# A change to a kernel

A Trainium2 kernel in raw Bass for eight cores. Each change is traced through the code before it is run; then its result is given, and at the end why.

## The inputs

From the reference program:

~~~python
kernel_name = 'mk_seq_postln_d1_jaxref_1024_518ee9'
def setup_inputs(seed: int = 0):
    np.random.seed(seed)
    _w = jnp.asarray
    def _L0_attn_setup():
        import jax, jax.numpy as jnp
        import numpy as np
        GAMMA = 0.9
        SCALE_BASE = 512.0
        def _xpos(x, downscale=False):
            B, L, D = x.shape
            half = D // 2
            scale_vec = (jnp.arange(0, D, 2, dtype=jnp.float32) + 0.4 * D) / (1.4 * D)
            power = jnp.arange(L, dtype=jnp.float32) / SCALE_BASE
            scale = scale_vec[None, :] ** power[:, None]
            if downscale:
                scale = 1.0 / scale
            inv_freq = 1.0 / 10000.0 ** (jnp.arange(half, dtype=jnp.float32) / half)
            sinusoid = jnp.arange(L, dtype=jnp.float32)[:, None] * inv_freq[None, :]
            sin = jnp.repeat(jnp.sin(sinusoid) * scale, 2, axis=-1)
            cos = jnp.repeat(jnp.cos(sinusoid) * scale, 2, axis=-1)
            x_even = x[..., 0::2]
            x_odd = x[..., 1::2]
            rot = jnp.stack((-x_odd, x_even), axis=-1).reshape(x.shape)
            return x * cos + rot * sin
        def _get_D(seq_len):
            n = jnp.arange(seq_len, dtype=jnp.float32)[:, None]
            m = jnp.arange(seq_len, dtype=jnp.float32)[None, :]
            D = GAMMA ** jnp.abs(n - m)
            return D
        key = jax.random.key(seed)
        k1, k2, k3, k4 = jax.random.split(key, 4)
        B, L, H, Dh = (8, 2048, 1024, 1024)
        X = jax.random.normal(k1, (B, L, H), dtype=jnp.float32)
        W_Q = jax.random.normal(k2, (H, Dh), dtype=jnp.float32) / H
        W_K = jax.random.normal(k3, (H, Dh), dtype=jnp.float32) / H
        W_V = jax.random.normal(k4, (H, Dh), dtype=jnp.float32) / H
        return {'X': X, 'W_Q': W_Q, 'W_K': W_K, 'W_V': W_V}
    _L0_attn_in = _L0_attn_setup()
    def _L0_ffn_setup():
        import jax, jax.numpy as jnp
        import numpy as np
        D_MODEL = 1024
        D_FF = 4096
        NUM_EXPERTS = 8
        TOP_K = 2
        BATCH = 4
        SEQ = 2048
        key = jax.random.key(seed)
        ks = jax.random.split(key, 8)
        s = 0.02
        x = jax.random.normal(ks[0], (BATCH, SEQ, D_MODEL), dtype=jnp.float32)
        router_w = jax.random.normal(ks[1], (D_MODEL, NUM_EXPERTS), dtype=jnp.float32) * s
        router_b = jnp.zeros((NUM_EXPERTS,), dtype=jnp.float32)
        W1 = jax.random.normal(ks[2], (NUM_EXPERTS, D_MODEL, D_FF), dtype=jnp.float32) * s
        b1 = jnp.zeros((NUM_EXPERTS, D_FF), dtype=jnp.float32)
        W2 = jax.random.normal(ks[3], (NUM_EXPERTS, D_FF, D_MODEL), dtype=jnp.float32) * s
        b2 = jnp.zeros((NUM_EXPERTS, D_MODEL), dtype=jnp.float32)
        return {'x': x, 'router_w': router_w, 'router_b': router_b, 'W1': W1, 'b1': b1, 'W2': W2, 'b2': b2}
    _L0_ffn_in = _L0_ffn_setup()
    _d = {
        "L0_attn_X": _L0_attn_in["X"],
        "L0_attn_W_Q": _L0_attn_in["W_Q"],
        "L0_attn_W_K": _L0_attn_in["W_K"],
        "L0_attn_W_V": _L0_attn_in["W_V"],
        "L0_ffn_router_w": _L0_ffn_in["router_w"],
        "L0_ffn_router_b": _L0_ffn_in["router_b"],
        "L0_ffn_W1": _L0_ffn_in["W1"],
        "L0_ffn_b1": _L0_ffn_in["b1"],
        "L0_ffn_W2": _L0_ffn_in["W2"],
        "L0_ffn_b2": _L0_ffn_in["b2"],
    }
    _x0 = _d["L0_attn_X"]
    _d["L0_attn_X"] = jax.random.normal(jax.random.fold_in(jax.random.key(seed), 1), (8, 4096, 1024), dtype=_x0.dtype)
    del _x0
    return _d
~~~

## The kernel

This version passes the check below. Parts that the changes do not touch are left out, as marked.

~~~python
import contextlib
import numpy as np
import ml_dtypes
import concourse.bass as bass
import concourse.mybir as mybir
from concourse.bass_utils import run_bass_kernel_spmd
F32 = mybir.dt.float32
BF16 = mybir.dt.bfloat16
I32 = mybir.dt.int32
U32 = mybir.dt.uint32
AF = mybir.ActivationFunctionType
ALU = mybir.AluOpType
AX = mybir.AxisListType.X
L = 4096
D = 1024
DC = 8
TC = 32
NQ = 32
DFF = 4096
FC = 32
NE = 8
BAND = 384
GW = 2 * BAND + 128
TT = 256
NTILE = 2 * L // TT + NE - 1
SEG = L
NSLOT = NE * SEG + TT
FAR = 1048576.0
K_IOTA, K_THR, K_TILE, K_BASE, K_COL, K_TOK, K_ONE = 0, 8, 23, 62, 70, 72, 104
K_ALL = 112
GAMMA = 0.9
EPS = 1e-5
def _constants():
# ... lines 34 to 58 left out
    perm = np.concatenate([np.arange(0, D, 2), np.arange(1, D, 2)])
    return cq, sq, ck, sk, g, small, consts, empty, perm
def win_chunks(t):
    return max(0, t - BAND // 128), min(TC, t + 1 + BAND // 128)
# ... lines 63 to 65 left out
    def up(self):
        self.n += 1
        return self.n
def build():
# ... lines 70 to 78 stand in the diff
    sk_d = nc.dram_tensor("sk", [512, L], F32, kind="ExternalInput").ap()
    g_d = nc.dram_tensor("gband", [128, GW], F32, kind="ExternalInput").ap()
    sm_d = nc.dram_tensor("small", [128, 384], BF16, kind="ExternalInput").ap()
    k_d = nc.dram_tensor("consts", [128, K_ALL], F32, kind="ExternalInput").ap()
    empty_d = nc.dram_tensor("empty", [NSLOT, 4], I32, kind="ExternalInput").ap()
    rw_d = nc.dram_tensor("rw", [D, NE], F32, kind="ExternalInput").ap()
    rbb_d = nc.dram_tensor("rbb", [128, NE], F32, kind="ExternalInput").ap()
    wf_d = [nc.dram_tensor(f"wf{j}", [NE * 128, 8192], F32, kind="ExternalInput").ap() for j in range(8)]
# ... lines 87 to 91 left out
    slot_d = nc.dram_tensor("slot_s", [NSLOT, 4], I32, kind="Internal").ap()
# ... lines 93 to 97 left out
        def sb(self, name, shape, dtype):
            self.off = (self.off + 31) & ~31
            t = nc.alloc_sbuf_tensor_at(name, shape, dtype, offset=self.off)
            self.off += int(np.prod(shape[1:])) * (2 if dtype == BF16 else 4)
            assert self.off <= SB_LIMIT, (name, self.off)
            return t
    P = Bump(SB_BASE)
    sm_s = P.sb("sm_s", [128, 384], BF16)
    id_s, below_s, every_s = sm_s[:, 0:128], sm_s[:, 128:256], sm_s[:, 256:384]
    k_s = P.sb("k_s", [128, K_ALL], F32)
    rbb_s = P.sb("rbb_s", [128, NE], F32)
# ... lines 109 to 111 left out
    s1_s = P.sb("s1_s", [128, 16], F32)
    zq_s = P.sb("zq_s", [128, 4], F32)
    mq_s = P.sb("mq_s", [128, 4], F32)
    dq_s = P.sb("dq_s", [128, 4], F32)
    eq_s = P.sb("eq_s", [128, 4], F32)
# ... lines 117 to 141 left out
    sl_s = [P.sb(f"sl{i}", [128, 8], I32) for i in range(5)]
    b1_s = [P.sb(f"b1{i}", [128, FC], F32) for i in range(2)]
    persist_end = P.off
    A = Bump(persist_end)
    kt_s = [A.sb(f"kt{c}", [128, L], BF16) for c in range(DC)]
# ... lines 147 to 172 stand in the diff
    assert Z.off == kv_end
    xg_s = [Z.sb(f"xg{i}", [128, 2 * D], BF16) for i in range(2)]
    ag_s = Z.sb("ag_s", [128, 2 * D], F32)
    h_s = Z.sb("h_s", [128, FC * TT], BF16)
    xT_s = [Z.sb(f"xT{i}", [128, DC * TT], BF16) for i in range(2)]
# ... lines 178 to 180 left out
    psA = nc.alloc_psum_tensor("psA", [128, 1024], F32)
    psA2 = nc.alloc_psum_tensor("psA2", [128, 1024], F32)
    psB = nc.alloc_psum_tensor("psB", [128, 1024], F32)
    psT = nc.alloc_psum_tensor("psT", [128, 1024], BF16)
    psC = nc.alloc_psum_tensor("psC", [128, 512], F32)
    stack = contextlib.ExitStack()
    sem = lambda name: stack.enter_context(nc.semaphore(name))
    with stack:
# ... lines 189 to 196 stand in the diff
        k_ps = sem("k_ps")
        v_ps = sem("v_ps")
        kf_cp = sem("kf_cp")
        v_cp = sem("v_cp")
        k_rot = sem("k_rot")
        dve = sem("dve")
        act = sem("act")
        xq_ld = [sem(f"xq_ld{i}") for i in range(2)]
# ... lines 205 to 212 stand in the diff
        exp_done = sem("exp_done")
        dq_done = sem("dq_done")
        eq_done = sem("eq_done")
        pb_done = sem("pb_done")
        pt_ps = sem("pt_ps")
        pt_cp = sem("pt_cp")
        pv_ps = sem("pv_ps")
        v1_add = sem("v1_add")
# ... lines 221 to 223 left out
        x2k_done = sem("x2k_done")
        x2_ps = sem("x2_ps")
        x2t_cp = sem("x2t_cp")
        x2k_wr = [sem(f"x2k_wr{i}") for i in range(2)]
        sum_wr = [sem(f"sum_wr{i}") for i in range(2)]
        empty_wr = sem("empty_wr")
        r_ps = sem("r_ps")
        lg_up = sem("lg_up")
# ... lines 232 to 236 left out
        base_up = sem("base_up")
# ... lines 238 to 245 left out
        w1_ld = [sem(f"w1_ld{g}") for g in range(4)]
        w2_ld = [sem(f"w2_ld{g}") for g in range(4)]
# ... lines 248 to 254 left out
        yv_done = sem("yv_done")
        out_done = sem("out_done")
# ... lines 257 to 273 stand in the diff
                    e.wait_ge(k_rot, 2 * (idx - 1))
# ... lines 275 to 326 stand in the diff
        def pool_scatter(e, u):
            sl = u % 2
            e.wait_ge(si_done, u + 1)
            e.wait_ge(pay_done, u + 1)
            if u == 0:
                e.wait_ge(empty_wr, 16)
            for k in range(2):
# ... lines 334 to 347 stand in the diff
                    e.dma_start(out=sum_d[u * 128:(u + 1) * 128, :], in_=x2k_t[u % 2][:]).then_inc(sum_wr[u % 2], 16)
                if t >= 3:
                    pool_scatter(e, t - 3)
                for g in range(3):
# ... lines 352 to 361 stand in the diff
        def pool_slots(e, i):
            if i >= 5:
# ... lines 364 to 406 left out
        def pool_sums_in(e, i):
# ... lines 408 to 410 left out
            for h in range(2):
                e.indirect_dma_start(ag_s[:, h * D:(h + 1) * D], None, sum_d,
# ... lines 413 to 422 stand in the diff
                e.wait_ge(x2k_wr[i], 16 * NQ // 2)
                e.wait_ge(sum_wr[i], 16 * NQ // 2)
# ... lines 425 to 428 left out
            pool_slots(e, 1)
            pool_slots(e, 2)
# ... lines 431 to 436 stand in the diff
                    pool_sums_out(e, i - 1)
                pool_sums_in(e, i)
# ... lines 439 to 457 left out
        @block.gpsimd
        def _(e):
# ... lines 460 to 498 stand in the diff
                for di in range(DC):
                    mm = e.matmul(psB[:, do * 128:(do + 1) * 128],
# ... lines 501 to 522 stand in the diff
                    mm = e.matmul(psB[:, nb * 512:(nb + 1) * 512], pt_s[:, i * 128:(i + 1) * 128],
                                  v_s[lo + i][:, nb * 512:(nb + 1) * 512],
                                  start=(i == 0), stop=(i == hi - lo - 1))
            mm.then_inc(pv_ps, 1)
        def pe_scores(e, t, q):
            ps = psA if q % 2 == 0 else psA2
            if t == 0 and q < 2:
                e.wait_ge(kf_cp, 64)
                e.wait_ge(v_cp, 32)
                e.wait_ge(k_rot, 64)
            else:
# ... lines 534 to 549 stand in the diff
        def pe_rank(e, u):
            e.wait_ge(oh_done, u + 1)
            e.wait_ge(lg_up, u + 1)
            if u >= 1:
                e.wait_ge(base_up, u)
            e.matmul(psC[:, 8:16], below_s, ohb_s[u % 2][:], start=True, stop=True)
            e.matmul(psC[:, 16:24], every_s, ohb_s[u % 2][:], start=True, stop=True).then_inc(rank_ps, 1)
        def pe_router(e, u):
            e.wait_ge(x2t_cp, u + 1)
# ... lines 559 to 591 stand in the diff
            if 2 * i + h >= 1:
                e.wait_ge(xT_cp, 2 * i + h)
            for c in range(DC):
                tr = e.transpose(psT[:, c * 128:(c + 1) * 128],
                                 xg_s[i % 2][:, h * D + c * 128:h * D + (c + 1) * 128], id_s)
            tr.then_inc(xT_ps, 1)
        def pe_first(e, i, g):
            e.wait_ge(w1_ld[g], 16 * (i + 1))
            for k in range(4):
                n = 16 * i + 4 * g + k
                ps = psA if n % 4 < 2 else psA2
# ... lines 603 to 644 left out
        def _(e):
            pe_kv(e)
# ... lines 647 to 708 stand in the diff
            e.bn_stats(bst_s[:, 6:12], vbuf[:, 512:1024]).then_inc(dve, 1)
# ... lines 710 to 716 left out
            e.tensor_scalar(s1_s[:, 13:14], mv_s[:, 1:2], EPS, None, op0=ALU.add).then_inc(vep_done, 1)
            e.wait_ge(rstd_done, i + 1)
            e.scalar_tensor_tensor(s1_s[:, 12:13], mv_s[:, 0:1], -1.0, s1_s[:, 11:12],
                                   op0=ALU.mult, op1=ALU.mult).then_inc(nmr_done, 1)
        def dve_ln1(e, t):
            e.wait_ge(pv_ps, t + 1)
            e.wait_ge(xr_ld[t % 2], 16 * (t // 2 + 1))
            if t >= 1:
                e.wait_ge(x2k_done, t)
            e.tensor_add(v1_s[:], psB[:], xr_s[t % 2][:]).then_inc(v1_add, 1)
            e.wait_ge(v1_add, t + 1)
            dve_norm(e, v1_s[:], t)
# ... lines 729 to 738 stand in the diff
            e.tensor_tensor(b, mq_s[:, 2:3], mq_s[:, 3:4], ALU.min).then_inc(dve, 1)
# ... lines 740 to 747 stand in the diff
            e.reduce_sum(zz, t4, axis=AX).then_inc(dve, 1)
            e.wait_ge(dve, v.up())
            e.reciprocal(rz, zz).then_inc(dve, 1)
            e.wait_ge(dve, v.up())
            e.tensor_scalar(rq_s[:], eq_s[:], rz, None, op0=ALU.mult).then_inc(dve, 1)
            e.wait_ge(dve, v.up())
            lo, hi = win_chunks(t)
# ... lines 755 to 813 left out
        def dve_place(e, u):
            sl = u % 2
            e.wait_ge(rank_ps, u + 1)
            if u == 0:
                e.tensor_copy(base_s[:], k_s[:, K_BASE:K_BASE + 8]).then_inc(dve, 1)
                e.wait_ge(dve, v.up())
            else:
                e.wait_ge(base_up, u)
            e.tensor_add(pos_s[:], psC[:, 8:16], base_s[:]).then_inc(dve, 1)
            e.wait_ge(dve, v.up())
            e.tensor_add(base_s[:], psC[:, 16:24], base_s[:]).then_inc(base_up, 1)
            for k in range(2):
                e.tensor_mul(pr_s[:, 8 * k:8 * k + 8], oh_s[sl][:, 8 * k:8 * k + 8], pos_s[:]).then_inc(dve, 1)
                v.up()
            e.wait_ge(dve, v.n)
            e.reduce_sum(rk_s[:], pr_s[:].rearrange("p (k x) -> p k x", x=8), axis=AX).then_inc(dve, 1)
            e.wait_ge(dve, v.up())
            if u >= 2:
                e.wait_ge(slot_wr[sl], 32 * (u // 2))
            e.tensor_copy(si_s[sl][:], rk_s[:]).then_inc(si_done, 1)
        def dve_map(e):
# ... lines 835 to 876 left out
            e.tensor_scalar(row_s[:], ei_s[:], 128.0, k_s[:, K_COL:K_COL + 1], op0=ALU.mult, op1=ALU.add).then_inc(dve, 1)
# ... lines 878 to 882 left out
            e.tensor_scalar(st_s[:, 1:NTILE], st_s[:, 1:NTILE], FAR, None, op0=ALU.mult).then_inc(dve, 1)
# ... lines 884 to 908 stand in the diff
            if i >= 2:
                e.wait_ge(h_ps, 16 * (i - 1))
            e.tensor_copy(xT_s[i % 2][:].rearrange("p (c n) -> p c n", n=TT)[:, :, h * 128:(h + 1) * 128],
                          psT[:].rearrange("p (c n) -> p c n", n=128)).then_inc(xT_cp, 1)
# ... lines 913 to 919 left out
        def dve_finish(e, i, j):
            nb, h = j // 2, j % 2
# ... lines 922 to 953 left out
            dve_experts(e)
# ... lines 955 to 966 stand in the diff
            e.wait_ge(act, a_.up())
            if i >= 1:
                e.wait_ge(nmr_done, i)
            e.activation(s1_s[:, 11:12], s1_s[:, 10:11], AF.Exp, scale=-0.5).then_inc(rstd_done, 1)
            e.wait_ge(rstd_done, i + 1)
            e.wait_ge(nmr_done, i + 1)
            e.activation(dst, vbuf, AF.Identity, bias=s1_s[:, 12:13], scale=s1_s[:, 11:12]).then_inc(done, 1)
        def act_exp(e, t, q):
            ps = psA if q % 2 == 0 else psA2
            e.wait_ge(m_done, 4 * t + q + 1)
            if t >= 1 and q == 0:
                e.wait_ge(pb_done, t)
            e.activation(exp_s[:, q * 1024:(q + 1) * 1024], ps[:], AF.Exp, bias=mq_s[:, q:q + 1],
                         accum_out=zq_s[:, q:q + 1]).then_inc(exp_done, 1)
# ... lines 981 to 1028 stand in the diff
            act_norm(e, yv_s[:, h * D:(h + 1) * D], on_s[:, h * D:(h + 1) * D], out_done, NQ + 2 * i + h)
        def act_experts(e):
            for i in range(NTILE):
# ... lines 1032 to 1034 left out
                for fc in range(FC):
                    n, b = 16 * i + fc // 2, fc % 2
                    ps = psA if n % 4 < 2 else psA2
# ... lines 1038 to 1051 left out
def kernel(L0_attn_X, L0_attn_W_Q, L0_attn_W_K, L0_attn_W_V,
           L0_ffn_router_w, L0_ffn_router_b, L0_ffn_W1, L0_ffn_b1,
# ... lines 1054 to 1062 stand in the diff
    w2 = np.asarray(L0_ffn_W2, f32).reshape(NE, 2, 16, 128, 2, 512).transpose(4, 1, 0, 3, 2, 5).reshape(
        4, NE, 128, 16, 512)
    wf = [np.ascontiguousarray(w[j]).reshape(NE * 128, 8192) for w in (w1, w2) for j in range(4)]
    b1 = np.ascontiguousarray(
        np.asarray(L0_ffn_b1, f32).reshape(NE, FC, 128).transpose(0, 2, 1)).reshape(NE * 128, FC)
# ... lines 1068 to 1083 left out
~~~

## The check

Each version is built for the chip and then run in the instruction-level simulator with its race detector on. The run must end, and the outputs must be finite and agree with the reference within bounds. A version can fail by a data race, a semaphore race, a deadlock, NaN or inf, wrong values, a read of memory that it has not written, or a refusal by the build. The simulator fills memory that was never written with NaN and refuses most reads of bytes that still belong to an earlier tile.

## Change 1, to the kernel above

~~~diff
--- before.py
+++ after.py
@@ -70,9 +70,9 @@
     nc = bass.Bass("TRN2", target_bir_lowering=False)
     xt = nc.dram_tensor("xt", [D, L], F32, kind="ExternalInput").ap()
     xtok = nc.dram_tensor("xtok", [L, D], F32, kind="ExternalInput").ap()
-    wq_d = nc.dram_tensor("wq", [D, D], F32, kind="ExternalInput").ap()
-    wk_d = nc.dram_tensor("wk", [D, D], F32, kind="ExternalInput").ap()
-    wv_d = nc.dram_tensor("wv", [D, D], F32, kind="ExternalInput").ap()
+    wq_d = nc.dram_tensor("wq", [128, DC * D], F32, kind="ExternalInput").ap()
+    wk_d = nc.dram_tensor("wk", [4 * 128, 2048], F32, kind="ExternalInput").ap()
+    wv_d = nc.dram_tensor("wv", [2 * 128, 4096], F32, kind="ExternalInput").ap()
     cq_d = nc.dram_tensor("cq", [512, L], F32, kind="ExternalInput").ap()
     sq_d = nc.dram_tensor("sq", [512, L], F32, kind="ExternalInput").ap()
     ck_d = nc.dram_tensor("ck", [512, L], F32, kind="ExternalInput").ap()
@@ -147,26 +147,30 @@
     v_s = [A.sb(f"v{c}", [128, D], BF16) for c in range(TC)]
     kv_end = A.off
     Z = Bump(kv_end)
-    w0_s = Z.sb("w0_s", [128, 2 * DC * D], BF16)
+    wk_s = [Z.sb(f"wk{i}", [128, 2048], BF16) for i in range(4)]
+    wv_s = [Z.sb(f"wv{i}", [128, 4096], BF16) for i in range(2)]
     xsl_s = [Z.sb(f"xsl{i}", [128, DC * 512], BF16) for i in range(2)]
-    kf_s = Z.sb("kf_s", [128, 2048], F32)
+    kr_s = Z.sb("kr_s", [128, 1024], F32)
+    kf_s = [Z.sb("kf0", [128, 1024], F32)]
     cs_s = [Z.sb(f"cs{i}", [128, 1024], F32) for i in range(2)]
+    kf_s.append(Z.sb("kf1", [128, 1024], F32))
     Z = Bump(kv_end)
     wqb_s = Z.sb("wqb_s", [128, DC * D], BF16)
-    xq_s = [Z.sb(f"xq{i}", [128, D], BF16) for i in range(2)]
-    cqs_s = [Z.sb(f"cqs{i}", [128, 512], F32) for i in range(2)]
-    sqs_s = [Z.sb(f"sqs{i}", [128, 512], F32) for i in range(2)]
-    xr_s = [Z.sb(f"xr{i}", [128, D], F32) for i in range(2)]
     exp_s = Z.sb("exp_s", [128, L], BF16)
-    pb_s = Z.sb("pb_s", [128, GW], BF16)
-    qt_s = Z.sb("qt_s", [128, D], BF16)
-    pt_s = Z.sb("pt_s", [128, 7 * 128], BF16)
     v1_s = Z.sb("v1_s", [128, D], F32)
     x2k_t = [Z.sb(f"x2k_t{i}", [128, D], BF16) for i in range(2)]
+    xq_s = [Z.sb(f"xq{i}", [128, D], BF16) for i in range(2)]
+    cqs_s = [Z.sb("cqs0", [128, 512], F32)]
+    sqs_s = [Z.sb("sqs0", [128, 512], F32)]
+    cqs_s.append(Z.sb("cqs1", [128, 512], F32))
+    sqs_s.append(Z.sb("sqs1", [128, 512], F32))
     x2t_t = [Z.sb(f"x2t_t{i}", [128, D], BF16) for i in range(2)]
-    qf_s = Z.sb("qf_s", [128, D], F32)
-    rsc_s = Z.sb("rsc_s", [128, 512], F32)
+    qt_s = [Z.sb(f"qt{i}", [128, D], BF16) for i in range(2)]
+    rsc_s = Z.sb("rsc_s", [128, 1024], F32)
+    pb_s = Z.sb("pb_s", [128, GW], BF16)
+    pt_s = Z.sb("pt_s", [128, 7 * 128], BF16)
     g_s = Z.sb("g_s", [128, GW], F32)
+    xr_s = [Z.sb(f"xr{i}", [128, D], F32) for i in range(2)]
     Z = Bump(persist_end)
     w2_s = [Z.sb(f"w2g{g}", [128, 8192], BF16) for g in range(4)]
     w1_s = [Z.sb(f"w1g{g}", [128, 8192], BF16) for g in range(4)]
@@ -189,8 +193,8 @@
         pre_ld = sem("pre_ld")
         g_ld = sem("g_ld")
         rw_ld = sem("rw_ld")
-        wk_ld = sem("wk_ld")
-        wv_ld = sem("wv_ld")
+        wk_ld = [sem(f"wk_ld{i}") for i in range(4)]
+        wv_ld = [sem(f"wv_ld{i}") for i in range(2)]
         wq_ld = sem("wq_ld")
         xsl_ld = [sem(f"xsl_ld{i}") for i in range(2)]
         cs_ld = [sem(f"cs_ld{i}") for i in range(2)]
@@ -205,8 +209,7 @@
         cqs_ld = [sem(f"cqs_ld{i}") for i in range(2)]
         xr_ld = [sem(f"xr_ld{i}") for i in range(2)]
         q_ps = sem("q_ps")
-        qf_a = sem("qf_a")
-        qf_v = sem("qf_v")
+        q_free = sem("q_free")
         q_rot = sem("q_rot")
         s_ps = sem("s_ps")
         m_done = sem("m_done")
@@ -257,17 +260,12 @@
         sum_up = sem("sum_up")
         out_wr = sem("out_wr")
         block = stack.enter_context(nc.Block())
-        def wait_kv_end(e):
-            e.wait_ge(k_ps, 64)
-            e.wait_ge(v_ps, 32)
-            e.wait_ge(kf_cp, 64)
-            e.wait_ge(v_cp, 32)
-            e.wait_ge(k_rot, 64)
+        def kv_order(tb):
+            idx = range(4 * tb, 4 * tb + 4)
+            if tb in (0, 7):
+                return [("k", i) for i in idx] + [("v", i) for i in idx]
+            return [(kind, i) for i in idx for kind in ("k", "v")]
         def sp_kv(e):
-            e.dma_start(out=sm_s[:], in_=sm_d).then_inc(pre_ld, 16)
-            e.dma_start(out=k_s[:], in_=k_d).then_inc(pre_ld, 16)
-            e.dma_start(out=rbb_s[:], in_=rbb_d).then_inc(pre_ld, 16)
-            e.dma_start(out=slot_d, in_=empty_d).then_inc(empty_wr, 16)
             for idx in range(32):
                 tb, pr, sl = idx // 4, idx % 4, idx % 2
                 if idx >= 2:
@@ -275,52 +273,71 @@
                 row, col = slice(pr * 128, (pr + 1) * 128), slice(tb * 512, (tb + 1) * 512)
                 e.dma_start(out=cs_s[sl][:, 0:512], in_=ck_d[row, col]).then_inc(cs_ld[sl], 16)
                 e.dma_start(out=cs_s[sl][:, 512:1024], in_=sk_d[row, col]).then_inc(cs_ld[sl], 16)
-        def sp_tile_loads(e, t):
+                if idx == 8:
+                    e.dma_start(out=sm_s[:], in_=sm_d).then_inc(pre_ld, 16)
+                    e.dma_start(out=k_s[:], in_=k_d).then_inc(pre_ld, 16)
+                    e.dma_start(out=rbb_s[:], in_=rbb_d).then_inc(pre_ld, 16)
+                    e.dma_start(out=slot_d, in_=empty_d).then_inc(empty_wr, 16)
+        def sp_turns(e, t):
             sl = t % 2
             tok = slice(t * 128, (t + 1) * 128)
             if t >= 2:
-                e.wait_ge(q_rot, 8 * (t - 1))
+                e.wait_ge(q_rot, 2 * (t - 1))
             e.dma_start(out=cqs_s[sl][:].rearrange("p (c n) -> p c n", n=128),
                         in_=cq_d.rearrange("(c p) n -> p c n", p=128)[:, :, tok]).then_inc(cqs_ld[sl], 16)
             e.dma_start(out=sqs_s[sl][:].rearrange("p (c n) -> p c n", n=128),
                         in_=sq_d.rearrange("(c p) n -> p c n", p=128)[:, :, tok]).then_inc(cqs_ld[sl], 16)
+        def sp_rows(e, t):
             if t >= 2:
                 e.wait_ge(v1_add, t - 1)
-            e.dma_start(out=xr_s[sl][:], in_=xtok[tok, :]).then_inc(xr_ld[sl], 16)
+            e.dma_start(out=xr_s[t % 2][:], in_=xtok[t * 128:(t + 1) * 128, :]).then_inc(xr_ld[t % 2], 16)
         def sp_attention(e):
-            wait_kv_end(e)
+            e.wait_ge(v_ps, 28)
+            e.wait_ge(k_ps, 56)
+            sp_turns(e, 0)
+            e.wait_ge(k_rot, 64)
             e.dma_start(out=g_s[:], in_=g_d).then_inc(g_ld, 16)
-            sp_tile_loads(e, 0)
-            sp_tile_loads(e, 1)
+            sp_rows(e, 0)
+            sp_rows(e, 1)
+            e.wait_ge(v_ps, 32)
+            e.wait_ge(k_ps, 64)
+            sp_turns(e, 1)
             for t in range(NQ + 1):
+                if t + 2 < NQ:
+                    sp_turns(e, t + 2)
                 if t >= 1:
                     tok = slice((t - 1) * 128, t * 128)
                     e.wait_ge(x2k_done, t)
                     e.dma_start(out=x2k_d[tok, :], in_=x2k_t[(t - 1) % 2][:]).then_inc(x2k_wr[(t - 1) % 2], 16)
-                if 2 <= t + 1 < NQ:
-                    sp_tile_loads(e, t + 1)
+                    if t + 1 < NQ:
+                        sp_rows(e, t + 1)
         @block.sync
         def _(e):
             sp_kv(e)
             sp_attention(e)
             e.wait_ge(out_wr, 32 * NTILE)
+        def pool_slab(e, tb):
+            if tb >= 2:
+                e.wait_ge(v_ps, 4 * (tb - 1))
+                e.wait_ge(k_ps, 8 * (tb - 1))
+            e.dma_start(out=xsl_s[tb % 2][:].rearrange("p (c n) -> p c n", n=512),
+                        in_=xt.rearrange("(c p) n -> p c n", p=128)[:, :, tb * 512:(tb + 1) * 512]
+                        ).then_inc(xsl_ld[tb % 2], 16)
         def pool_kv(e):
+            pool_slab(e, 0)
+            for i in range(4):
+                e.dma_start(out=wk_s[i][:], in_=wk_d[i * 128:(i + 1) * 128, :]).then_inc(wk_ld[i], 16)
+            for i in range(2):
+                e.dma_start(out=wv_s[i][:], in_=wv_d[i * 128:(i + 1) * 128, :]).then_inc(wv_ld[i], 16)
+            pool_slab(e, 1)
             e.dma_start(out=rwb_s[:].rearrange("p (c e) -> p c e", e=NE),
                         in_=rw_d.rearrange("(c p) e -> p c e", p=128)).then_inc(rw_ld, 16)
-            e.dma_start(out=w0_s[:, 0:DC * D].rearrange("p (c n) -> p c n", n=D),
-                        in_=wk_d.rearrange("(c p) n -> p c n", p=128)).then_inc(wk_ld, 16)
-            e.dma_start(out=w0_s[:, DC * D:2 * DC * D].rearrange("p (c n) -> p c n", n=D),
-                        in_=wv_d.rearrange("(c p) n -> p c n", p=128)).then_inc(wv_ld, 16)
-            for tb in range(8):
-                if tb >= 2:
-                    e.wait_ge(v_ps, 4 * (tb - 1))
-                e.dma_start(out=xsl_s[tb % 2][:].rearrange("p (c n) -> p c n", n=512),
-                            in_=xt.rearrange("(c p) n -> p c n", p=128)[:, :, tb * 512:(tb + 1) * 512]
-                            ).then_inc(xsl_ld[tb % 2], 16)
+            for tb in range(2, 8):
+                pool_slab(e, tb)
         bound = {}
         def pool_tile_load(e, t):
             if t >= 2:
-                e.wait_ge(q_ps, 8 * (t - 1))
+                e.wait_ge(q_ps, t - 1)
             e.dma_start(out=xq_s[t % 2][:].rearrange("p (c n) -> p c n", n=128),
                         in_=xt.rearrange("(c p) n -> p c n", p=128)[:, :, t * 128:(t + 1) * 128]
                         ).then_inc(xq_ld[t % 2], 16)
@@ -334,14 +351,15 @@
                 e.indirect_dma_start(slot_d, bass.IndirectOffsetOnAxis(si_s[sl][:, k:k + 1], 0),
                                      pay_s[sl][:, 4 * k:4 * k + 4], None).then_inc(slot_wr[sl], 16)
         def pool_attention(e):
-            wait_kv_end(e)
-            e.dma_start(out=wqb_s[:].rearrange("p (c n) -> p c n", n=D),
-                        in_=wq_d.rearrange("(c p) n -> p c n", p=128)).then_inc(wq_ld, 16)
+            e.wait_ge(v_ps, 28)
+            e.wait_ge(k_ps, 56)
             pool_tile_load(e, 0)
             pool_tile_load(e, 1)
+            e.wait_ge(k_ps, 64)
+            e.dma_start(out=wqb_s[:], in_=wq_d).then_inc(wq_ld, 16)
             for t in range(NQ + 3):
-                if 2 <= t + 1 < NQ:
-                    pool_tile_load(e, t + 1)
+                if t + 2 < NQ:
+                    pool_tile_load(e, t + 2)
                 if 1 <= t <= NQ:
                     u = t - 1
                     e.wait_ge(x2k_done, u + 1)
@@ -352,10 +370,13 @@
                     if t == 8 * g + 12:
                         e.wait_ge(pv_ps, 8 * g + 11)
                         e.dma_start(out=w1_s[g][:], in_=wf_d[g][0:128, :]).then_inc(w1_ld[g], 16)
-                if t == NQ:
+                if t == NQ - 1:
                     e.wait_ge(s_ps, 4 * NQ)
                     e.dma_start(out=w2_s[0][:], in_=wf_d[4][0:128, :]).then_inc(w2_ld[0], 16)
-            e.wait_ge(q_ps, 8 * NQ)
+                if t == NQ:
+                    e.wait_ge(pv_ps, NQ)
+                    e.dma_start(out=w1_s[3][:], in_=wf_d[3][0:128, :]).then_inc(w1_ld[3], 16)
+            e.wait_ge(q_ps, NQ)
             e.memset(xg_s[0][:], 0.0)
             e.memset(xg_s[1][:], 0.0)
             e.memset(ag_s[:], 0.0).then_inc(zero_done, 1)
@@ -413,10 +434,6 @@
                                      bass.IndirectOffsetOnAxis(sl_s[i % 5][:, 4 * h:4 * h + 1], 0),
                                      bounds_check=bound["token"], oob_is_err=False).then_inc(ag_ld, 16)
         def pool_experts(e):
-            e.wait_ge(pv_ps, NQ)
-            e.dma_start(out=w1_s[3][:], in_=wf_d[3][0:128, :]).then_inc(w1_ld[3], 16)
-            for g in range(1, 4):
-                e.dma_start(out=w2_s[g][:], in_=wf_d[4 + g][0:128, :]).then_inc(w2_ld[g], 16)
             e.wait_ge(map_done, 1)
             for i in range(2):
                 e.wait_ge(slot_wr[i], 32 * NQ // 2)
@@ -431,6 +448,8 @@
             pool_tokens(e, 0)
             pool_biases(e, 0)
             pool_tokens(e, 1)
+            for g in range(1, 4):
+                e.dma_start(out=w2_s[g][:], in_=wf_d[4 + g][0:128, :]).then_inc(w2_ld[g], 16)
             for i in range(NTILE):
                 more = i + 1 < NTILE
                 if i >= 1:
@@ -460,39 +479,50 @@
             pool_kv(e)
             pool_attention(e)
             pool_experts(e)
+        def pe_key(e, idx):
+            tb, pr = idx // 4, idx % 4
+            x = xsl_s[tb % 2]
+            if tb == 0:
+                e.wait_ge(wk_ld[pr], 16)
+            for half in range(2):
+                if idx >= 1:
+                    e.wait_ge(kf_cp, 2 * (idx - 1) + half + 1)
+                for di in range(DC):
+                    mm = e.matmul(psA[:, half * 512:(half + 1) * 512],
+                                  wk_s[pr][:, di * 256 + half * 128: di * 256 + half * 128 + 128],
+                                  x[:, di * 512:(di + 1) * 512],
+                                  start=(di == 0), stop=(di == DC - 1))
+                mm.then_inc(k_ps, 1)
+        def pe_value(e, idx):
+            tb, pr = idx // 4, idx % 4
+            x = xsl_s[tb % 2]
+            ps = psA2 if idx % 2 == 0 else psB
+            if idx >= 2:
+                e.wait_ge(v_cp, idx - 1)
+            for nb in range(2):
+                if idx == 0:
+                    e.wait_ge(wv_ld[nb], 16)
+                for di in range(DC):
+                    mm = e.matmul(ps[:, nb * 512:(nb + 1) * 512],
+                                  x[:, di * 512 + pr * 128: di * 512 + pr * 128 + 128],
+                                  wv_s[nb][:, di * 512:(di + 1) * 512],
+                                  start=(di == 0), stop=(di == DC - 1))
+            mm.then_inc(v_ps, 1)
         def pe_kv(e):
-            for idx in range(32):
-                tb, pr = idx // 4, idx % 4
-                x = xsl_s[tb % 2]
+            for tb in range(8):
                 e.wait_ge(xsl_ld[tb % 2], 16 * (tb // 2 + 1))
-                if idx == 0:
-                    e.wait_ge(wk_ld, 16)
-                for half, do in ((0, pr), (1, pr + 4)):
-                    if idx >= 1:
-                        e.wait_ge(kf_cp, 2 * (idx - 1) + half + 1)
-                    for di in range(DC):
-                        mm = e.matmul(psA[:, half * 512:(half + 1) * 512],
-                                      w0_s[:, di * D + do * 128: di * D + do * 128 + 128],
-                                      x[:, di * 512:(di + 1) * 512],
-                                      start=(di == 0), stop=(di == DC - 1))
-                    mm.then_inc(k_ps, 1)
-                ps = psA2 if idx % 2 == 0 else psB
-                if idx == 0:
-                    e.wait_ge(wv_ld, 16)
-                if idx >= 2:
-                    e.wait_ge(v_cp, idx - 1)
-                for di in range(DC):
-                    for nb in range(2):
-                        mm = e.matmul(ps[:, nb * 512:(nb + 1) * 512],
-                                      x[:, di * 512 + pr * 128: di * 512 + pr * 128 + 128],
-                                      w0_s[:, DC * D + di * D + nb * 512: DC * D + di * D + (nb + 1) * 512],
-                                      start=(di == 0), stop=(di == DC - 1))
-                mm.then_inc(v_ps, 1)
+                for kind, idx in kv_order(tb):
+                    if kind == "k":
+                        pe_key(e, idx)
+                    else:
+                        pe_value(e, idx)
         def pe_q(e, t):
             e.wait_ge(xq_ld[t % 2], 16 * (t // 2 + 1))
             if t == 0:
                 e.wait_ge(wq_ld, 16)
                 e.wait_ge(v_cp, 32)
+            if t == 1:
+                e.wait_ge(q_free, 1)
             if t >= 2:
                 e.wait_ge(v1_add, t - 1)
             for do in range(DC):
@@ -501,22 +531,20 @@
                                   wqb_s[:, di * D + do * 128: di * D + do * 128 + 128],
                                   xq_s[t % 2][:, di * 128:(di + 1) * 128],
                                   start=(di == 0), stop=(di == DC - 1))
-                mm.then_inc(q_ps, 1)
+            mm.then_inc(q_ps, 1)
         def pe_probs_transpose(e, t):
             lo, hi = win_chunks(t)
             e.wait_ge(pb_done, t + 1)
             if t == 0:
                 e.wait_ge(pre_ld, 48)
-            if t >= 1:
-                e.wait_ge(x2t_cp, t)
+            if t >= 2:
+                e.wait_ge(x2t_cp, t - 1 if t < NQ - 1 else NQ - 1)
             for i in range(hi - lo):
                 tr = e.transpose(psT[:, i * 128:(i + 1) * 128], pb_s[:, i * 128:(i + 1) * 128], id_s)
             tr.then_inc(pt_ps, 1)
         def pe_pv(e, t):
             lo, hi = win_chunks(t)
-            if t + 1 < NQ:
-                e.wait_ge(qf_a, 4 * (t + 2))
-                e.wait_ge(qf_v, 4 * (t + 2))
+            e.wait_ge(q_free, min(t + 3, NQ))
             e.wait_ge(pt_cp, t + 1)
             for i in range(hi - lo):
                 for nb in range(2):
@@ -534,16 +562,16 @@
                 e.wait_ge(exp_done, 4 * t + q - 1)
             for kb in range(2):
                 for di in range(DC):
-                    if q == 0 and kb == 0:
-                        e.wait_ge(q_rot, 8 * t + 2 * (di % 4) + di // 4 + 1)
+                    if q == 0 and kb == 0 and di % 4 == 0:
+                        e.wait_ge(q_rot, 2 * t + di // 4 + 1)
                     mm = e.matmul(ps[:, kb * 512:(kb + 1) * 512],
-                                  qt_s[:, di * 128:(di + 1) * 128],
+                                  qt_s[t % 2][:, di * 128:(di + 1) * 128],
                                   kt_s[di][:, q * 1024 + kb * 512: q * 1024 + (kb + 1) * 512],
                                   start=(di == 0), stop=(di == DC - 1))
             mm.then_inc(s_ps, 1)
         def pe_x2_transpose(e, t):
             e.wait_ge(x2k_done, t + 1)
-            e.wait_ge(pt_cp, t + 1)
+            e.wait_ge(pt_cp, min(t + 2, NQ) if t != NQ - 2 else NQ - 1)
             for c in range(DC):
                 tr = e.transpose(psT[:, c * 128:(c + 1) * 128], x2k_t[t % 2][:, c * 128:(c + 1) * 128], id_s)
             tr.then_inc(x2_ps, 1)
@@ -559,33 +587,39 @@
             if u == 0:
                 e.wait_ge(rw_ld, 16)
             if u >= 1:
-                e.wait_ge(lg_up, u)
-            if u >= 2:
-                e.wait_ge(base_up, u - 1)
+                e.wait_ge(base_up, u)
             for di in range(DC):
                 mm = e.matmul(psC[:, 0:NE], x2t_t[u % 2][:, di * 128:(di + 1) * 128],
                               rwb_s[:, di * NE:(di + 1) * NE], start=(di == 0), stop=(di == DC - 1))
             mm.then_inc(r_ps, 1)
         def pe_attention(e):
-            for t in range(NQ + 2):
-                if t < NQ:
-                    pe_q(e, t)
-                if 1 <= t <= NQ:
+            pe_q(e, 0)
+            for t in range(NQ):
+                pe_scores(e, t, 0)
+                if t + 1 < NQ:
+                    pe_q(e, t + 1)
+                pe_scores(e, t, 1)
+                if t >= 1:
                     pe_probs_transpose(e, t - 1)
+                if t >= 3:
+                    pe_rank(e, t - 3)
+                pe_scores(e, t, 2)
+                if t >= 1:
                     pe_pv(e, t - 1)
-                if t < NQ:
-                    pe_scores(e, t, 0)
-                    pe_scores(e, t, 1)
-                if 1 <= t <= NQ:
-                    pe_x2_transpose(e, t - 1)
-                if t < NQ:
-                    pe_scores(e, t, 2)
                 if t >= 2:
-                    pe_rank(e, t - 2)
-                if 1 <= t <= NQ:
-                    pe_router(e, t - 1)
-                if t < NQ:
-                    pe_scores(e, t, 3)
+                    pe_x2_transpose(e, t - 2)
+                pe_scores(e, t, 3)
+                if t >= 2:
+                    pe_router(e, t - 2)
+            pe_rank(e, NQ - 3)
+            pe_x2_transpose(e, NQ - 2)
+            pe_router(e, NQ - 2)
+            pe_probs_transpose(e, NQ - 1)
+            pe_pv(e, NQ - 1)
+            pe_rank(e, NQ - 2)
+            pe_x2_transpose(e, NQ - 1)
+            pe_router(e, NQ - 1)
+            pe_rank(e, NQ - 1)
         def pe_tokens(e, i, h):
             e.wait_ge(xg_ld[i % 2], 32 * (i // 2 + 1))
             e.wait_ge(x2t_cp, NQ)
@@ -647,62 +681,65 @@
             pe_attention(e)
             pe_experts(e)
         v = Steps()
+        def dve_value(e, idx):
+            ps = psA2 if idx % 2 == 0 else psB
+            e.wait_ge(v_ps, idx + 1)
+            e.tensor_copy(v_s[idx][:], ps[:]).then_inc(v_cp, 1)
+        def dve_key(e, idx):
+            tb, pr, sl = idx // 4, idx % 4, idx % 2
+            ke, ko = kf_s[sl][:, 0:512], kf_s[sl][:, 512:1024]
+            t1, t2 = kr_s[:, 0:512], kr_s[:, 512:1024]
+            col = slice(tb * 512, (tb + 1) * 512)
+            Ct, St = cs_s[sl][:, 0:512], cs_s[sl][:, 512:1024]
+            e.wait_ge(kf_cp, 2 * idx + 2)
+            e.wait_ge(cs_ld[sl], 32 * (idx // 2 + 1))
+            if idx >= 1:
+                e.wait_ge(k_rot, 2 * idx)
+            e.tensor_mul(t1, ke, Ct).then_inc(dve, 1)
+            v.up()
+            e.tensor_mul(t2, ko, St).then_inc(dve, 1)
+            e.wait_ge(dve, v.up())
+            e.tensor_sub(kt_s[pr][:, col], t1, t2).then_inc(k_rot, 1)
+            e.wait_ge(k_rot, 2 * idx + 1)
+            e.tensor_mul(t1, ko, Ct).then_inc(dve, 1)
+            v.up()
+            e.tensor_mul(t2, ke, St).then_inc(dve, 1)
+            e.wait_ge(dve, v.up())
+            e.tensor_add(kt_s[pr + 4][:, col], t1, t2).then_inc(k_rot, 1)
         def dve_kv(e):
-            ke, ko = kf_s[:, 0:512], kf_s[:, 512:1024]
-            t1, t2 = kf_s[:, 1024:1536], kf_s[:, 1536:2048]
-            for idx in range(32):
-                tb, pr, sl = idx // 4, idx % 4, idx % 2
-                ps = psA2 if idx % 2 == 0 else psB
-                col = slice(tb * 512, (tb + 1) * 512)
-                Ct, St = cs_s[sl][:, 0:512], cs_s[sl][:, 512:1024]
-                e.wait_ge(v_ps, idx + 1)
-                e.tensor_copy(v_s[idx][:], ps[:]).then_inc(v_cp, 1)
-                e.wait_ge(kf_cp, 2 * idx + 2)
-                e.wait_ge(cs_ld[sl], 32 * (idx // 2 + 1))
-                if idx >= 1:
-                    e.wait_ge(k_rot, 2 * idx)
-                e.tensor_mul(t1, ke, Ct).then_inc(dve, 1)
-                v.up()
-                e.tensor_mul(t2, ko, St).then_inc(dve, 1)
-                e.wait_ge(dve, v.up())
-                e.tensor_sub(kt_s[pr][:, col], t1, t2).then_inc(k_rot, 1)
-                e.wait_ge(k_rot, 2 * idx + 1)
-                e.tensor_mul(t1, ko, Ct).then_inc(dve, 1)
-                v.up()
-                e.tensor_mul(t2, ke, St).then_inc(dve, 1)
-                e.wait_ge(dve, v.up())
-                e.tensor_add(kt_s[pr + 4][:, col], t1, t2).then_inc(k_rot, 1)
+            for tb in range(8):
+                order = kv_order(tb)
+                if tb not in (0, 7):
+                    order = [order[i ^ 1] for i in range(8)]
+                for kind, idx in order:
+                    if kind == "k":
+                        dve_key(e, idx)
+                    else:
+                        dve_value(e, idx)
         def dve_q(e, t):
-            e.wait_ge(q_ps, 8 * t + 8)
+            sl = t % 2
+            qe, qo = psB[:, 0:512], psB[:, 512:1024]
+            t1, t2 = rsc_s[:, 0:512], rsc_s[:, 512:1024]
+            Ct, St = cqs_s[sl][:], sqs_s[sl][:]
+            e.wait_ge(q_ps, t + 1)
+            e.wait_ge(cqs_ld[sl], 32 * (t // 2 + 1))
+            e.wait_ge(k_rot, 64)
             if t >= 1:
-                e.wait_ge(q_rot, 8 * t)
-            for do in range(4, 8):
-                e.tensor_copy(qf_s[:, do * 128:(do + 1) * 128], psB[:, do * 128:(do + 1) * 128]).then_inc(qf_v, 1)
-            sl = t % 2
-            t1, t2 = rsc_s[:, 0:128], rsc_s[:, 128:256]
-            t3, t4 = rsc_s[:, 256:384], rsc_s[:, 384:512]
-            e.wait_ge(cqs_ld[sl], 32 * (t // 2 + 1))
-            if t >= 1:
-                e.wait_ge(s_ps, 4 * t)
-            for pr in range(4):
-                qe = qf_s[:, pr * 128:(pr + 1) * 128]
-                qo = qf_s[:, (pr + 4) * 128:(pr + 5) * 128]
-                Ct = cqs_s[sl][:, pr * 128:(pr + 1) * 128]
-                St = sqs_s[sl][:, pr * 128:(pr + 1) * 128]
-                e.wait_ge(qf_a, 4 * t + pr + 1)
-                e.wait_ge(qf_v, 4 * t + pr + 1)
-                if 8 * t + 2 * pr >= 1:
-                    e.wait_ge(q_rot, 8 * t + 2 * pr)
-                e.tensor_mul(t1, qe, Ct).then_inc(dve, 1)
-                v.up()
-                e.tensor_mul(t2, qo, St).then_inc(dve, 1)
-                e.wait_ge(dve, v.up())
-                e.tensor_sub(qt_s[:, pr * 128:(pr + 1) * 128], t1, t2).then_inc(q_rot, 1)
-                e.tensor_mul(t3, qo, Ct).then_inc(dve, 1)
-                v.up()
-                e.tensor_mul(t4, qe, St).then_inc(dve, 1)
-                e.wait_ge(dve, v.up())
-                e.tensor_add(qt_s[:, (pr + 4) * 128:(pr + 5) * 128], t3, t4).then_inc(q_rot, 1)
+                e.wait_ge(q_rot, 2 * t)
+            if t >= 2:
+                e.wait_ge(s_ps, 4 * (t - 1))
+            e.tensor_mul(t1, qe, Ct).then_inc(dve, 1)
+            v.up()
+            e.tensor_mul(t2, qo, St).then_inc(dve, 1)
+            e.wait_ge(dve, v.up())
+            e.tensor_sub(qt_s[sl][:, 0:512], t1, t2).then_inc(q_rot, 1)
+            e.wait_ge(q_rot, 2 * t + 1)
+            e.tensor_mul(t1, qo, Ct).then_inc(dve, 1)
+            v.up()
+            e.tensor_mul(t2, qe, St).then_inc(q_free, 1)
+            e.wait_ge(dve, v.n)
+            e.wait_ge(q_free, t + 1)
+            e.tensor_add(qt_s[sl][:, 512:1024], t1, t2).then_inc(q_rot, 1)
         def dve_norm(e, vbuf, i):
             e.bn_stats(bst_s[:, 0:6], vbuf[:, 0:512]).then_inc(dve, 1)
             v.up()
@@ -729,10 +766,11 @@
         def dve_max(e, t, q):
             ps = psA if q % 2 == 0 else psA2
             e.wait_ge(s_ps, 4 * t + q + 1)
+            if t >= 1 and q == 0:
+                e.wait_ge(eq_done, t)
             e.reduce_max(mq_s[:, q:q + 1], ps[:], axis=AX, negate=True).then_inc(m_done, 1)
-        def dve_softmax_tail(e, t):
+        def dve_least(e, t):
             a, b, mn = s1_s[:, 0:1], s1_s[:, 1:2], s1_s[:, 2:3]
-            t4, zz, rz = s1_s[:, 4:8], s1_s[:, 8:9], s1_s[:, 9:10]
             e.wait_ge(m_done, 4 * t + 4)
             e.tensor_tensor(a, mq_s[:, 0:1], mq_s[:, 1:2], ALU.min).then_inc(dve, 1)
             v.up()
@@ -740,8 +778,9 @@
             e.wait_ge(dve, v.up())
             e.tensor_tensor(mn, a, b, ALU.min).then_inc(dve, 1)
             e.wait_ge(dve, v.up())
-            for q in range(4):
-                e.tensor_sub(dq_s[:, q:q + 1], mn, mq_s[:, q:q + 1]).then_inc(dq_done, 1)
+            e.tensor_scalar(dq_s[:], mq_s[:], -1.0, mn, op0=ALU.mult, op1=ALU.add).then_inc(dq_done, 1)
+        def dve_probs(e, t):
+            t4, zz, rz = s1_s[:, 4:8], s1_s[:, 8:9], s1_s[:, 9:10]
             e.wait_ge(eq_done, t + 1)
             e.tensor_mul(t4, zq_s[:], eq_s[:]).then_inc(dve, 1)
             e.wait_ge(dve, v.up())
@@ -884,25 +923,33 @@
             e.wait_ge(dve, v.up())
             e.tensor_add(wix_s[:, 1:NTILE], st_s[:, 1:NTILE], row_s[:, 1:NTILE]).then_inc(map_done, 1)
         def dve_attention(e):
-            wait_kv_end(e)
-            for t in range(NQ + 3):
-                if t < NQ:
-                    dve_q(e, t)
-                    if t >= 1:
-                        dve_ln1(e, t - 1)
-                    dve_max(e, t, 0)
-                if 2 <= t < NQ + 2:
-                    dve_choose(e, t - 2)
-                if t < NQ:
-                    dve_max(e, t, 1)
+            dve_q(e, 0)
+            for t in range(NQ):
+                if t >= 1:
+                    dve_least(e, t - 1)
+                if t >= 3:
+                    dve_choose(e, t - 3)
+                if t >= 1:
+                    dve_probs(e, t - 1)
+                dve_max(e, t, 0)
+                if t + 1 < NQ:
+                    dve_q(e, t + 1)
+                dve_max(e, t, 1)
                 if t >= 3:
                     dve_place(e, t - 3)
-                if t < NQ:
-                    dve_max(e, t, 2)
-                    dve_max(e, t, 3)
-                    dve_softmax_tail(e, t)
-                if t == NQ:
+                dve_max(e, t, 2)
+                if t >= 1:
                     dve_ln1(e, t - 1)
+                dve_max(e, t, 3)
+            dve_least(e, NQ - 1)
+            dve_choose(e, NQ - 3)
+            dve_probs(e, NQ - 1)
+            dve_place(e, NQ - 3)
+            dve_choose(e, NQ - 2)
+            dve_ln1(e, NQ - 1)
+            dve_place(e, NQ - 2)
+            dve_choose(e, NQ - 1)
+            dve_place(e, NQ - 1)
             dve_map(e)
         def dve_tokens(e, i, h):
             e.wait_ge(xT_ps, 2 * i + h + 1)
@@ -955,12 +1002,12 @@
         a_ = Steps()
         def act_kv(e):
             for idx in range(32):
-                if idx >= 1:
-                    e.wait_ge(k_rot, 2 * idx)
+                if idx >= 2:
+                    e.wait_ge(k_rot, 2 * (idx - 1))
                 for half in range(2):
                     e.wait_ge(k_ps, 2 * idx + half + 1)
                     cols = slice(half * 512, (half + 1) * 512)
-                    e.copy(kf_s[:, cols], psA[:, cols]).then_inc(kf_cp, 1)
+                    e.copy(kf_s[idx % 2][:, cols], psA[:, cols]).then_inc(kf_cp, 1)
         def act_norm(e, vbuf, dst, done, i):
             e.wait_ge(vep_done, i + 1)
             e.activation(s1_s[:, 10:11], s1_s[:, 13:14], AF.Ln).then_inc(act, 1)
@@ -981,48 +1028,53 @@
         def act_choose(e, u):
             e.wait_ge(nd_done, u + 1)
             e.activation(ga_s[:, 1:2], ga_s[:, 0:1], AF.Exp).then_inc(e2_done, 1)
+        def act_rest(e, t):
+            e.wait_ge(dq_done, t + 1)
+            e.wait_ge(exp_done, 4 * t + 4)
+            e.activation(eq_s[:], dq_s[:], AF.Exp).then_inc(eq_done, 1)
+        def act_probs_copy(e, u):
+            lo, hi = win_chunks(u)
+            e.wait_ge(pt_ps, u + 1)
+            if u >= 1:
+                e.wait_ge(pv_ps, u)
+            e.copy(pt_s[:, 0:(hi - lo) * 128], psT[:, 0:(hi - lo) * 128]).then_inc(pt_cp, 1)
+        def act_x2t_copy(e, u):
+            e.wait_ge(x2_ps, u + 1)
+            if u >= 2:
+                e.wait_ge(r_ps, u - 1)
+            e.copy(x2t_t[u % 2][:], psT[:]).then_inc(x2t_cp, 1)
+        def act_ln1(e, u):
+            e.wait_ge(v1_add, u + 1)
+            if u >= 2:
+                e.wait_ge(x2k_wr[u % 2], 16 * (u // 2))
+                e.wait_ge(sum_wr[u % 2], 16 * (u // 2))
+                e.wait_ge(x2_ps, u - 1)
+            act_norm(e, v1_s[:], x2k_t[u % 2][:], x2k_done, u)
         def act_attention(e):
-            for t in range(NQ + 2):
-                if t < NQ:
-                    if t >= 1:
-                        e.wait_ge(q_rot, 8 * t)
-                    e.wait_ge(q_ps, 8 * t + 4)
-                    for do in range(4):
-                        e.copy(qf_s[:, do * 128:(do + 1) * 128], psB[:, do * 128:(do + 1) * 128]).then_inc(qf_a, 1)
-                if 1 <= t <= NQ:
-                    u = t - 1
-                    lo, hi = win_chunks(u)
-                    e.wait_ge(pt_ps, u + 1)
-                    if u >= 1:
-                        e.wait_ge(pv_ps, u)
-                    e.copy(pt_s[:, 0:(hi - lo) * 128], psT[:, 0:(hi - lo) * 128]).then_inc(pt_cp, 1)
-                    if t == NQ:
-                        act_choose(e, t - 2)
-                    e.wait_ge(v1_add, u + 1)
-                    if u >= 2:
-                        e.wait_ge(x2k_wr[u % 2], 16 * (u // 2))
-                        e.wait_ge(sum_wr[u % 2], 16 * (u // 2))
-                        e.wait_ge(x2_ps, u - 1)
-                    act_norm(e, v1_s[:], x2k_t[u % 2][:], x2k_done, u)
-                if t < NQ:
-                    act_exp(e, t, 0)
-                    if t >= 2:
-                        act_choose(e, t - 2)
-                    act_exp(e, t, 1)
-                if 1 <= t <= NQ:
-                    u = t - 1
-                    e.wait_ge(x2_ps, u + 1)
-                    if u >= 2:
-                        e.wait_ge(r_ps, u - 1)
-                    e.copy(x2t_t[u % 2][:], psT[:]).then_inc(x2t_cp, 1)
-                if t < NQ:
-                    act_exp(e, t, 2)
-                    act_exp(e, t, 3)
-                    e.wait_ge(dq_done, 4 * t + 4)
-                    e.wait_ge(exp_done, 4 * t + 4)
-                    e.activation(eq_s[:], dq_s[:], AF.Exp).then_inc(eq_done, 1)
-                if t == NQ + 1:
-                    act_choose(e, t - 2)
+            for t in range(NQ):
+                if t >= 1:
+                    act_exp(e, t - 1, 3)
+                    act_rest(e, t - 1)
+                if t >= 3:
+                    act_choose(e, t - 3)
+                act_exp(e, t, 0)
+                if t >= 1:
+                    act_probs_copy(e, t - 1)
+                act_exp(e, t, 1)
+                act_exp(e, t, 2)
+                if t >= 2:
+                    act_x2t_copy(e, t - 2)
+                if t >= 1:
+                    act_ln1(e, t - 1)
+            act_exp(e, NQ - 1, 3)
+            act_rest(e, NQ - 1)
+            act_choose(e, NQ - 3)
+            act_x2t_copy(e, NQ - 2)
+            act_probs_copy(e, NQ - 1)
+            act_choose(e, NQ - 2)
+            act_ln1(e, NQ - 1)
+            act_x2t_copy(e, NQ - 1)
+            act_choose(e, NQ - 1)
         def act_tile_norm(e, i, h):
             if h == 0 and i >= 1:
                 e.wait_ge(out_wr, 32 * i)
@@ -1054,9 +1106,12 @@
            L0_ffn_W2, L0_ffn_b2):
     cq, sq, ck, sk, g, small, consts, empty, perm = _constants()
     f32 = np.float32
-    wq_p = np.ascontiguousarray(np.asarray(L0_attn_W_Q, f32)[:, perm])
-    wk_p = np.ascontiguousarray(np.asarray(L0_attn_W_K, f32)[:, perm])
-    wv = np.ascontiguousarray(np.asarray(L0_attn_W_V, f32))
+    wq_p = np.ascontiguousarray(
+        np.asarray(L0_attn_W_Q, f32)[:, perm].reshape(DC, 128, D).transpose(1, 0, 2)).reshape(128, DC * D)
+    wk_p = np.ascontiguousarray(
+        np.asarray(L0_attn_W_K, f32)[:, perm].reshape(DC, 128, 2, 4, 128).transpose(3, 1, 0, 2, 4)).reshape(512, 2048)
+    wv = np.ascontiguousarray(
+        np.asarray(L0_attn_W_V, f32).reshape(DC, 128, 2, 512).transpose(2, 1, 0, 3)).reshape(256, 4096)
     rbb = np.ascontiguousarray(np.broadcast_to(
         np.asarray(L0_ffn_router_b, f32)[None, :], (128, NE)))
     w1 = np.asarray(L0_ffn_W1, f32).reshape(NE, DC, 128, 4, 1024).transpose(3, 0, 2, 1, 4)
~~~

### Trace

1. Hunks in order.
 - DRAM shapes of `wq`, `wk`, `wv` become packed, and the host reshapes follow.
 - The SBUF overlay after `kv_end` is reordered: `wk_s`, `wv_s`, `kr_s`, two `kf_s`, two `qt_s`; `w0_s` and `qf_s` go.
 - Semaphores: `wk_ld` x4, `wv_ld` x2; `q_free` replaces `qf_a`, `qf_v`.
 - `wait_kv_end` goes and `kv_order` comes; the SP loads are split into turns and rows.
 - Pool: slab order, `q_ps` now once per tile, weight loads moved.
 - PE: `pe_key`, `pe_value`, `pe_q`, `pe_pv`, `pe_scores`, a new `pe_attention` order.
 - DVE: keys, `dve_q` straight from `psB`, softmax split, new order.
 - ACT: double `kf_s`, helper functions, new order.

2. Packed weights. `wk` is reshaped to (di, p, half, pr, c) and transposed to (pr, p, di, half, c). The matmul reads `wk_s[pr][:, di * 256 + half * 128: ...]`, which is that order. `wv` becomes (nb, p, di, c), read as `wv_s[nb][:, di * 512:...]`. `wq` becomes (p, di, n). All three agree. The loads cast F32 to BF16 and are issued on gpsimd, where the Trainium skill allows a casting DMA.

3. Overlay in bytes from `kv_end`, key phase: wk 0–16384, wv 16384–32768, xsl0 32768–40960, xsl1 40960–49152, kr 49152–53248, kf0 53248–57344, cs0 57344–61440, cs1 61440–65536, kf1 65536–69632. Attention: wqb 0–16384, exp, v1 and x2k to 32768, xq, cqs0 and sqs0 to 40960, cqs1, sqs1 and x2t to 49152, qt to 53248, rsc to 57344, pb and pt to 60928, g to 64512, xr to 72704.

4. Can the removed `wait_kv_end` let an early DMA hit live bytes? xq, cqs0 and sqs0 cover xsl0, last used by slab 6; `e.wait_ge(v_ps, 28)` and `e.wait_ge(k_ps, 56)` cover slab 6 exactly. wqb follows `e.wait_ge(k_ps, 64)`. g and xr cover cs0, cs1 and kf1, and follow `e.wait_ge(k_rot, 64)`. cqs1 and sqs1 follow 32 and 64. These writes are ordered.

5. Key phase by hand. In slab 0 PE does keys 0–3, then values 0–3. Key 1 half 0 waits for `kf_cp` 1. ACT key 2 waits for `k_rot` 2, which is DVE key 0. Value 2 waits for `v_cp` 1; DVE reaches value 0 after key 3 and needs only `v_ps` 1. In slab 1 DVE takes v4 then k4; PE issues k4 then v4, and v4 needs `v_cp` 3, already made. Slab 7 repeats slab 0's form. The phase drains with `k_ps` 64, `v_ps` 32, `k_rot` 64.

6. `dve_q` operands: each multiply takes one input from `psB` and one from SBUF, which respects the skill's limit of one PSUM tensor input per VectorE instruction. `q_free` sits on the last `psB` read, `e.tensor_mul(t2, qe, St).then_inc(q_free, 1)`; the preceding read of `qo` is earlier in a queue the skill calls strict FIFO.

7. Now the order on `psB`. `pe_q` writes it and `pe_pv` writes it. The new PE order is q(0); trip 0: scores(0,0), q(1), scores(0,1..3); trip 1: scores(1,0), q(2), scores(1,1), probs_transpose(0), scores(1,2), pv(0). So the sequence is q0, q1, q2, pv0, q3, pv1. `pe_pv` agrees with it: `e.wait_ge(q_free, min(t + 3, NQ))` makes pv(0) wait for three Q tiles.

8. Does the wait in `pe_q` agree with that order? The line kept is `if t >= 2:` / `e.wait_ge(v1_add, t - 1)`. For q(2) this is `v1_add` >= 1. The increment is in `dve_ln1`: `e.tensor_add(v1_s[:], psB[:], xr_s[t % 2][:]).then_inc(v1_add, 1)`, behind `e.wait_ge(pv_ps, t + 1)`. The first increment thus needs `pv_ps` 1, which comes from the end of pv(0).

9. pv(0) stands after q(2) on the PE queue. The waits are in PE program order, and the skill's only reordering there is pulling LDWEIGHTS ahead; matmuls stay in order. q(2) waits for pv(0), and pv(0) cannot issue before q(2). Even if issued, pv(0) would want `q_free` 3, which needs q(2)'s `q_ps` 3.

10. Is trip 1 actually reached? q(0) needs `wq_ld`, `xq_ld` and `v_cp` 32, all supplied. q(1) waits for `q_free` 1, made by `dve_q(e, 0)`. Scores(0,0) wait for `q_rot` 1 and 2, also made. DVE does max(0,0), q(1), max(0,1..3). Scores(0,2) and (0,3) need `exp_done` 1 and 2, which ACT gives after `m_done`. Scores(1,0) need `exp_done` 3, and `qt_s[1]` from q(1). PE then arrives at q(2) with `v1_add` at 0.

11. Could another engine free it? DVE on trip 1 does least(0), probs(0), max(1,0), then `dve_q(e, 2)`, which waits for `q_ps` 3; `dve_ln1(e, 0)` is later still. ACT stands at copying the probabilities on `pt_ps` 1. SP waits for `x2k_done` 1 at the latest. No printed line increments `v1_add` elsewhere. In the old order pv(t-2) preceded q(t), so the count t - 1 was reachable; now pv(t-3) is the last before q(t), and only t - 2 is.

12. Remaining places. The `qt_s` slot is reused behind `e.wait_ge(s_ps, 4 * (t - 1))`, which is scores of tile t-2 complete. `xr_s` slot t+1 waits for `v1_add` t, the right tile. `pe_probs_transpose` of tile 2 waits for `x2t_cp` 1, matching the transpose order P0, P1, X0, P2, X1. These need PE to pass trip 1.

13. Weighing: layouts, overlays and the key phase hold. The cycle q(2) → `v1_add` 1 → `pv_ps` 1 → pv(0), queued behind q(2), holds on every schedule and comes before any output, so the forecast is a hang early in attention.

Verdict before the run: it deadlocks (chance of passing: 3 in 100).

### Result

The version deadlocked.

~~~text
DeadlockException: Deadlock detected!
simulate(): machine quiescent with 5 timeline(s) still parked — deadlock:
  Core 0: PE waits for DVE, DVE waits for PE.
  Core 0: PE is stuck at I-3932 (EventSemaphore, just before kernel.py:530): v1_add (Sem139) is 0 and must be >= 1. DVE I-28358 (TensorTensor, kernel.py:763) would add 1, but comes 21 instructions after I-28337, where DVE is stuck; 31 more instructions would add to it.
  Core 0: DVE is stuck at I-28337 (EventSemaphore, just after kernel.py:771): q_ps (Sem127) is 2 and must be >= 3. PE I-3996 (Matmult, kernel.py:530) would add 1, but comes 64 instructions after I-3932, where PE is stuck; 29 more instructions would add to it.
  Core 0: ACT is stuck at I-33403 (EventSemaphore, just before kernel.py:1040): pt_ps (Sem136) is 0 and must be >= 1. PE I-4019 (Matmult, kernel.py:543) would add 1, but comes 87 instructions after I-3932, where PE is stuck; 31 more instructions would add to it.
  Core 0: SP is stuck at I-301 (EventSemaphore, just before kernel.py:311): x2k_done (Sem143) is 0 and must be >= 1. ACT I-33416 (Activation, kernel.py:1020) would add 1, but comes 13 instructions after I-33403, where ACT is stuck; 31 more instructions would add to it.
  Core 0: PL is stuck at I-549 (EventSemaphore, just before kernel.py:366): x2k_done (Sem143) is 0 and must be >= 1. ACT I-33416 (Activation, kernel.py:1020) would add 1, but comes 13 instructions after I-33403, where ACT is stuck; 31 more instructions would add to it.
~~~

## Trying a fix

Steps 7 to 11 found this: PE is stuck before q(2) with `v1_add` 0 against 1, and DVE with `q_ps` 2 against 3. A repair must protect the preceding `psB` reader: `q_free` for tiles 1 and 2, `v1_add` t - 2 from tile 3.

~~~diff
--- before.py
+++ after.py
@@ -522,8 +522,8 @@
                 e.wait_ge(wq_ld, 16)
                 e.wait_ge(v_cp, 32)
-            if t == 1:
-                e.wait_ge(q_free, 1)
-            if t >= 2:
-                e.wait_ge(v1_add, t - 1)
+            if 1 <= t <= 2:
+                e.wait_ge(q_free, t)
+            if t >= 3:
+                e.wait_ge(v1_add, t - 2)
             for do in range(DC):
                 for di in range(DC):
~~~

The `psB` order q0, q1, q2, pv0, q3 now has reachable waits: q(2) follows the reads of q(1), and q(3) follows `dve_ln1(e, 0)`. The last pv(30), with no Q tile before it, is covered by `pb_done` 31, and pv(31) by `x2k_done` 31. The recounted tail drains. Risk remains in left-out lines of the expert phase and in `q_free`, which marks only the second `psB` read. Chance of passing: 82 in 100.

The patched version passed the check.

The pass confirms that the key phase, attention and the expert phase drain with these waits. It was not run on a chip. The patch cures the fault: the `psB` order and the early Q tiles stay, and each new wait guards the preceding reader. The forecast's "marks only the second `psB` read" is false: four multiplies in `dve_q` read `psB`, and `q_free` sits on the fourth. Nor is pv(30) the last PV tile: pv(31) is, and pv(30) only has no Q tile between pv(29) and itself. No run tested the `q_free` line alone.

## Why change 1 failed

The deciding rule is code order plus the Trainium skill's statement that TensorE matmuls stay in program order, with only LDWEIGHTS pulled ahead. Before the change pv(t-2) preceded q(t) on PE, so `v1_add` t - 1 was reachable and covered the last reader of `psB`. A chip would hang on the unpatched version too (not run).

The trace in hindsight. The forecast of a hang early in attention was right, and steps 7 to 9 decided it; they hold. Recounted: the overlay ends at 72704, `exp_done` 3 precedes scores(1,0), and the reachable counts are t - 1 before the change and t - 2 after it. The message confirms the places that step 11 gives for DVE, ACT and SP, and shows that the key phase of step 5 drains. The failing run stops too early to test the later waits of step 12; the pass of the patched version covers those unchanged lines in the simulator. No deciding step rested on left-out lines.

To carry over. When a software-pipelined loop issues a producer one trip earlier on an in-order engine, recount every wait in it: find the last instruction before it in the new order that can lead to the awaited count, starting with the first trips.
